# A change to a kernel

A Trainium2 kernel in Tile for eight cores. Each change is traced through the code before it is run; then its result is given, and at the end why.

## The inputs

From the reference program:

~~~python
kernel_name = 'mk_adj_preln_d2_adj_128_f04f2d'
~~~

The reference program's inputs, by name, type and shape, before any split over the cores:

~~~text
x: bfloat16 [8192, 128]
adj: bfloat16 [8192, 8192]
L0_gnn_W: bfloat16 [128, 128]
L0_gnn_b: bfloat16 [128]
L0_gnn_a_s: bfloat16 [128, 1]
L0_gnn_a_r: bfloat16 [128, 1]
L1_gnn_weight: bfloat16 [128, 128]
L1_gnn_bias: bfloat16 [128]
~~~

## The kernel

This version passes the check below.

~~~python
from contextlib import ExitStack
import concourse.bass as bass
from concourse import mybir
from concourse.kernels.custom_comms.mesh import tile_mesh_allgather_device
DT = mybir.dt
BF, F32, I32, U32 = DT.bfloat16, DT.float32, DT.int32, DT.uint32
ALU = mybir.AluOpType
AF = mybir.ActivationFunctionType
AX = mybir.AxisListType
PSUM = bass.MemoryType.PSUM
N, D, NC = 8192, 128, 8
HW = 132
GROUPS = [list(range(8))]
VT = [
    (0, 0, 8, 16, 0, 48, 0, 9),
    (0, 8, 16, 8, 24, 24, 3, 13),
    (0, 24, 32, 4, 24, 24, 7, 19),
    (0, 56, 64, 2, 24, 24, 12, 27),
    (0, 120, 8, 16, 0, 8, 19, 27),
    (1, 0, 128, 1, 48, 32, 0, 12),
    (2, 0, 128, 1, 48, 24, 0, 10),
    (3, 0, 128, 1, 32, 24, 0, 8),
    (4, 0, 128, 1, 32, 24, 0, 8),
    (5, 0, 128, 1, 32, 24, 0, 7),
    (6, 0, 128, 1, 32, 24, 0, 7),
    (7, 0, 128, 1, 32, 24, 0, 6),
]
NB = [27, 12, 10, 8, 8, 7, 7, 6]
GROUPED = ((1, 2), (4, 5), (6, 7), (3,), (0,))
SPARSE = (4, 5, 6, 7)
NT = 3
PIECES = {1: 0, 3: 2, 5: 4, 6: 6, 7: 7}
KP = 48
def input_shard_spec():
    return {}
def kernel(tc, ins, outs):
    nc = tc.nc
    x, adj, out = ins["x"], ins["adj"], outs[0]
    pid = nc.sync.partition_id()
    adj_c = adj[:, :].rearrange("(a c) j -> c a j", c=NC)
    x_c = x[:, :].rearrange("(a c) d -> c a d", c=NC)
    htab = nc.dram_tensor("htab", [N, HW], BF)
    o1tab = nc.dram_tensor("o1tab", [N, D], BF)
    def columns(tab):
        return tab[:, :].rearrange("(p k t) d -> p k t d", p=128, k=8)
    def gather_columns(dst, src):
        tile_mesh_allgather_device(tc, dst, src, "R (k a) t d -> S (a R) k t d", sizes={"k": 8, "a": 16},
                                   replica_groups=GROUPS)
    with ExitStack() as es:
        cst = es.enter_context(tc.tile_pool(name="cst", bufs=1))
        wk = es.enter_context(tc.tile_pool(name="wkX", bufs=1))
        psm = es.enter_context(tc.tile_pool(name="psm", bufs=1, space=PSUM))
        pab = es.enter_context(tc.tile_pool(name="pab", bufs=2, space=PSUM))
        pkw = es.enter_context(tc.tile_pool(name="pkw", bufs=2, space=PSUM))
        esb = es.enter_context(ExitStack())
        big = esb.enter_context(tc.tile_pool(name="big", bufs=1))
        at = [big.tile([128, 4, 64, 128], BF, name=f"at{h}") for h in range(2)]
        esA = esb.enter_context(ExitStack())
        pw = esA.enter_context(tc.tile_pool(name="wkA", bufs=1))
        W = pw.tile([128, D], BF, name="W")
        nc.sync.dma_start(W[:], ins["L0_gnn_W"][:, :])
        asr = pw.tile([128, 3], BF, name="asr")
        nc.sync.dma_start(asr[:, 0:1], ins["L0_gnn_a_s"][:, :])
        nc.sync.dma_start(asr[:, 1:2], ins["L0_gnn_a_r"][:, :])
        nc.sync.dma_start(asr[:, 2:3], ins["L0_gnn_b"][:].unsqueeze(1))
        xo = pw.tile([128, 8, D], BF, name="xo")
        nc.sync.dma_start(xo[:], x_c[bass.ds(pid, 1), :, :].rearrange("c (t p) d -> p (c t) d", p=128))
        W1 = cst.tile([128, D], BF, name="W1")
        nc.sync.dma_start(W1[:], ins["L1_gnn_weight"][:, :])
        bia = cst.tile([128, 1], BF, name="bia")
        nc.sync.dma_start(bia[:], ins["L1_gnn_bias"][:].unsqueeze(1))
        nat = [at[1][:, t, :, :].rearrange("p a b -> p (a b)") for t in range(NT)]
        for t in range(NT):
            nc.sync.dma_start(nat[t], adj_c[bass.ds(pid, 1), t * 128:(t + 1) * 128, :].rearrange("c a j -> (c a) j"))
        def transpose_rows(t):
            nc.sync.dma_start_transpose(
                at[t // 4][:, t % 4, :, :], adj_c[bass.ds(pid, 1), t * 128:(t + 1) * 128, :].rearrange("c a j -> (c a) j"))
        idf = pw.tile([128, 128], F32, name="idf")
        nc.vector.memset(idf[:], 1.0)
        nc.gpsimd.affine_select(idf[:], idf[:], pattern=[[-1, 128]], compare_op=ALU.is_equal, fill=0.0,
                                base=0, channel_multiplier=1)
        idb = cst.tile([128, 128], BF, name="idb")
        nc.vector.tensor_copy(idb[:], idf[:])
        onesb = cst.tile([128, 128], BF, name="onesb")
        nc.vector.memset(onesb[:], 1.0)
        onesf = pw.tile([128, 128], F32, name="onesf")
        nc.vector.memset(onesf[:], 1.0)
        half = cst.tile([128, 2], F32, name="half")
        nc.vector.memset(half[:, 0:1], -0.5)
        nc.vector.memset(half[:, 1:2], 0.5)
        pint = cst.tile([128, 1], I32, name="pint")
        nc.gpsimd.iota(pint[:], pattern=[[0, 1]], base=0, channel_multiplier=1)
        iri = pw.tile([128, 256], I32, name="iri", bufs=1)
        nc.gpsimd.iota(iri[:], pattern=[[1, 256]], base=0, channel_multiplier=0)
        ziw = pw.tile([128, KP + 128], I32, name="ziw", bufs=1)
        nc.gpsimd.iota(ziw[:], pattern=[[1, KP + 128]], base=128 - KP, channel_multiplier=0)
        wtp = psm.tile([128, 128], BF, name="wtp", tag="sm")
        nc.tensor.transpose(wtp[:], W[:], idb[:])
        Wx = cst.tile([128, 129], BF, name="Wx")
        nc.scalar.copy(Wx[:, 0:128], wtp[:])
        up = psm.tile([128, 2], F32, name="up", tag="sm")
        nc.tensor.matmul(up[:], lhsT=W[:], rhs=asr[:, 0:2], start=True, stop=True)
        us = cst.tile([128, 1], F32, name="us")
        nc.vector.tensor_copy(us[:], up[:, 0:1])
        nc.vector.tensor_copy(Wx[:, 128:129], up[:, 1:2])
        bx = cst.tile([1, 129], BF, name="bx")
        bp = psm.tile([1, 128], F32, name="bp", tag="sm")
        nc.tensor.matmul(bp[:], lhsT=asr[:, 2:3], rhs=idb[:], start=True, stop=True)
        nc.vector.tensor_copy(bx[:, 0:128], bp[:])
        cr3 = cst.tile([128, 3], F32, name="cr3")
        asf = cst.tile([128, 3], F32, name="asf")
        nc.vector.tensor_copy(asf[:], asr[:])
        nc.vector.tensor_scalar(cr3[:, 0:2], asf[:, 0:2], asf[:, 2:3], None, ALU.mult)
        nc.vector.tensor_copy(cr3[:, 2:3], up[:, 1:2])
        nc.vector.tensor_mul(cr3[:, 2:3], cr3[:, 2:3], cr3[:, 2:3])
        c3p = psm.tile([128, 3], F32, name="c3p", tag="sm")
        nc.tensor.matmul(c3p[:], lhsT=onesf[:], rhs=cr3[:], start=True, stop=True)
        c3 = cst.tile([128, 4], F32, name="c3")
        nc.vector.tensor_copy(c3[:, 0:3], c3p[:])
        nc.vector.tensor_copy(bx[:, 128:129], c3[0:1, 1:2])
        nc.vector.tensor_scalar(c3[:, 3:4], c3[:, 2:3], 128.0 * 1.02, None, ALU.mult)
        nc.gpsimd.tensor_tensor(c3[:, 3:4], c3[:, 3:4], half[:, 1:2], ALU.pow)
        nR = cst.tile([128, 4], F32, name="nR")
        nc.vector.tensor_scalar(nR[:, 0:1], c3[:, 3:4], c3[:, 1:2], -1.0, ALU.add, ALU.mult)
        nc.vector.tensor_scalar(nR[:, 1:2], nR[:, 0:1], 0.2, None, ALU.mult)
        nc.vector.tensor_scalar(nR[:, 2:3], nR[:, 0:1], 0.8, None, ALU.mult)
        nc.vector.tensor_sub(nR[:, 3:4], c3[:, 0:1], nR[:, 0:1])
        ovf = cst.tile([128, 5 * len(VT) + 1], F32, name="ovf")
        nc.vector.memset(ovf[:], 0.0)
        nc.vector.tensor_copy(ovf[:, 5 * len(VT):], c3[:, 3:4])
        def layernorm(pool, src, dst, nt):
            st = pool.tile([128, nt, 6], F32, name="st1", tag="st1")
            mv = pool.tile([128, nt, 2], F32, name="mv1", tag="mv1")
            for t in range(nt):
                nc.vector.bn_stats(st[:, t, :], src[:, t, :])
            for t in range(nt):
                nc.vector.bn_aggr(mv[:, t, :], st[:, t, :])
            rs = pool.tile([128, nt], F32, name="rs1", tag="rs1")
            nc.vector.tensor_scalar(rs[:], mv[:, :, 1], 1e-5, None, ALU.add)
            nc.gpsimd.tensor_tensor(rs[:], rs[:], half[:, 0:1].to_broadcast([128, nt]), ALU.pow)
            for t in range(nt):
                nc.vector.tensor_scalar(dst[:, t, :], src[:, t, :], mv[:, t, 0:1], rs[:, t:t + 1],
                                        ALU.subtract, ALU.mult)
        x2 = cst.tile([128, 8, D], F32, name="x2")
        nc.scalar.copy(x2[:], xo[:])
        hs = pw.tile([128, 8, HW], BF, name="hs")
        nc.vector.memset(hs[:, :, 128:132], 0.0)
        qr = pw.tile([128, 8, 2], F32, name="qr")
        e_own = cst.tile([128, 8], BF, name="e_own")
        e_bc = cst.tile([128, 8, 128], BF, name="e_bc")
        for g in range(0, 8, 4):
            ho = pw.tile([128, 4, D], F32, name="ho", tag="ho", bufs=2)
            layernorm(pw, xo[:, g:g + 4, :], ho, 4)
            hp_ = pab.tile([128, 4, 128], F32, name="hp_", tag="b")
            for t in range(4):
                nc.tensor.transpose(hp_[:, t, :], ho[:, t, :], idf[:])
            hoB = pw.tile([128, 4, 128], BF, name="hoB", tag="hoB", bufs=2)
            nc.scalar.activation(hoB[:], hp_[:], AF.Relu)
            hoT = pw.tile([128, 4, 128], F32, name="hoT", tag="hoT", bufs=2)
            nc.vector.tensor_scalar(hoT[:], hp_[:], 0.0, None, ALU.max)
            for i in range(0, 4, 2):
                hp = pab.tile([128, 2, 129], F32, name="hp", tag="a")
                for j in range(2):
                    nc.tensor.matmul(hp[:, j, :], lhsT=hoB[:, i + j, :], rhs=Wx[:], start=True, stop=False)
                    nc.tensor.matmul(hp[:, j, :], lhsT=onesb[0:1, :], rhs=bx[:], start=False, stop=True)
                t = g + i
                nc.scalar.activation(qr[:, t:t + 2, 0:1], hp[:, :, 128:129], AF.Exp, bias=nR[:, 1:2], scale=0.2)
                nc.scalar.activation(hs[:, t:t + 2, 129:130], hp[:, :, 128:129], AF.Exp, bias=nR[:, 2:3], scale=0.8)
                for j in range(2):
                    nc.vector.tensor_scalar(hs[:, t + j, 0:128], hp[:, j, 0:128], qr[:, t + j, 0:1], None, ALU.mult)
                nc.vector.tensor_copy(hs[:, t:t + 2, 128:129], qr[:, t:t + 2, 0:1])
            sp = psm.tile([128, 4, 128], F32, name="sp", tag="sm")
            nc.tensor.matmul(sp[:], lhsT=us[:].to_broadcast([128, 128]), rhs=hoT[:], start=True, stop=True)
            zz = pw.tile([128, 4, 128], F32, name="zz", tag="zz")
            nc.vector.tensor_scalar(zz[:], sp[:], nR[:, 3:4], 60.0, ALU.add, ALU.min)
            nc.scalar.activation(e_bc[:, g:g + 4, :], zz[:], AF.Exp, scale=0.8)
            spo = psm.tile([128, 4], F32, name="spo", tag="sm")
            for t in range(4):
                nc.tensor.matmul(spo[:, t:t + 1], lhsT=hoT[:, t, :], rhs=us[:], start=True, stop=True)
            zo = pw.tile([128, 4], F32, name="zo", tag="zo")
            nc.vector.tensor_scalar(zo[:], spo[:], nR[:, 3:4], 60.0, ALU.add, ALU.min)
            nc.scalar.activation(e_own[:, g:g + 4], zo[:], AF.Exp, scale=0.8)
        iorow = cst.tile([128, 128], BF, name="iorow")
        nc.vector.tensor_copy(iorow[:], iri[:, 0:128])
        iof = cst.tile([128, KP], F32, name="iof")
        nc.vector.tensor_copy(iof[:], iri[:, 0:KP])
        iof1 = cst.tile([128, KP], F32, name="iof1")
        nc.vector.tensor_scalar(iof1[:], iof[:], 1.0, None, ALU.add)
        firstc = cst.tile([128, KP], I32, name="firstc")
        nc.vector.tensor_scalar(firstc[:], iof[:], 0.0, 32.0, ALU.is_equal, ALU.mult)
        prow = cst.tile([128, 1], BF, name="prow")
        nc.vector.tensor_copy(prow[:], pint[:])
        iob1 = cst.tile([128, 1, 32], BF, name="iob1")
        nc.vector.tensor_scalar(iob1[:, 0, :], iri[:, 0:32], 1.0, None, ALU.add)
        zi = cst.tile([128, KP + 128], BF, name="zi")
        nc.vector.tensor_scalar(ziw[:], ziw[:], 127, None, ALU.bitwise_and)
        nc.vector.tensor_copy(zi[:], ziw[:])
        pm = pw.tile([128, 2], I32, name="pm", bufs=1)
        nc.vector.tensor_scalar(pm[:, 0:1], pint[:], 7, None, ALU.bitwise_and)
        nc.vector.tensor_scalar(pm[:, 1:2], pint[:], 3, None, ALU.logical_shift_right)
        pmf = pw.tile([128, 2], F32, name="pmf", bufs=1)
        nc.vector.tensor_copy(pmf[:], pm[:])
        e8 = pw.tile([128, 8], F32, name="e8", bufs=1)
        nc.vector.tensor_copy(e8[:], iri[:, 0:8])
        tb = cst.tile([128, 1, 8], F32, name="tb")
        nc.vector.tensor_scalar(tb[:, 0, :], e8[:], 64.0, 1.0, ALU.mult, ALU.add)
        p2 = pw.tile([128, 8], F32, name="p2", bufs=1)
        for b in range(8):
            nc.gpsimd.memset(p2[:, b:b + 1], float(1 << (13 + b)))
        maskc = cst.tile([128, 1, 8], I32, name="maskc")
        nc.vector.tensor_copy(maskc[:, 0, :], p2[:])
        sel8 = pw.tile([128, 8], F32, name="sel8", bufs=1)
        val = pw.tile([128, 1], F32, name="val", bufs=1)
        nc.vector.tensor_scalar(sel8[:], e8[:], pmf[:, 0:1], None, ALU.is_equal)
        nc.vector.tensor_mul(sel8[:], sel8[:], p2[:])
        nc.vector.reduce_sum(val[:], sel8[:], axis=AX.X)
        pk = cst.tile([128, 16], BF, name="pk")
        nc.vector.tensor_scalar(pk[:], iri[:, 0:16], pmf[:, 1:2], val[:], ALU.is_equal, ALU.mult)
        plo = cst.tile([1, 1, 16], BF, name="plo")
        nc.vector.tensor_scalar(plo[:, 0, :], iri[0:1, 0:16], 512.0, None, ALU.mult)
        wi = pw.tile([1, 2, 64], I32, name="wi")
        nc.vector.tensor_scalar(wi[:, 0, :], iri[0:1, 0:64], 3, None, ALU.logical_shift_right)
        nc.vector.tensor_scalar(wi[:, 1, :], iri[0:1, 0:64], 7, None, ALU.bitwise_and)
        phi = cst.tile([1, 64, 1], BF, name="phi")
        nc.vector.scalar_tensor_tensor(phi[:, :, 0], wi[:, 1, :], 8.0, wi[:, 0, :], ALU.mult, ALU.add)
        ioq = cst.tile([128, 144], BF, name="ioq")
        nc.vector.tensor_copy(ioq[:], iri[:, 0:144])
        zb = cst.tile([128, 128], BF, name="zb")
        nc.vector.memset(zb[:], 0.0)
        tri = {}
        for S in (1, 2, 4, 8, 16):
            sh = S.bit_length() - 1
            us_ = pw.tile([128, 1], I32, name="us_", tag="us_")
            nc.vector.tensor_scalar(us_[:], pint[:], sh, None, ALU.logical_shift_right)
            uf = pw.tile([128, 1], F32, name="uf", tag="uf")
            nc.vector.tensor_copy(uf[:], us_[:])
            vsi = pw.tile([128, 128], I32, name="vsi", tag="vsi")
            nc.vector.tensor_scalar(vsi[:], iri[:, 0:128], sh, None, ALU.logical_shift_right)
            vf = pw.tile([128, 128], BF, name="vf", tag="vf")
            nc.vector.tensor_copy(vf[:], vsi[:])
            for nm, op in (("lt", ALU.is_gt), ("le", ALU.is_ge)):
                m = cst.tile([128, 128], BF, name=f"tri{nm}{S}")
                nc.vector.tensor_scalar(m[:], vf[:], uf[:], None, op)
                tri[nm, S] = m
        Hs = big.tile([128, 8, 8, HW], BF, name="Hs", tag="hs")
        gather_columns(Hs[:], hs[:])
        for t in range(NT):
            for q in range(8):
                tp = pab.tile([128, 8, 128], BF, name="tp", tag="b")
                for j in range(8):
                    nc.tensor.transpose(tp[:, j, :], nat[t][:, (q * 8 + j) * 128:(q * 8 + j + 1) * 128], idb[:])
                nc.scalar.copy(at[0][:, t, q * 8:q * 8 + 8, :], tp[:])
        for t in range(NT, 8):
            transpose_rows(t)
        nc.sync.dma_start(columns(htab), Hs[:])
        esA.close()
        esA = esb.enter_context(ExitStack())
        wl = esA.enter_context(tc.tile_pool(name="wkL", bufs=1))
        rho = wl.tile([128, 8, 8], F32, name="rho")
        nc.scalar.copy(rho[:], Hs[:, :, :, 129])
        neg1 = wl.tile([128, 1], F32, name="neg1")
        nc.vector.memset(neg1[:], -1.0)
        h2o = wl.tile([128, 8, D], BF, name="h2o", tag="ho")
        wb = wk.tile([128, 1024], BF, name="wb")
        def add_pos(ps, us, S):
            k, n = 16 // S, len(range(64)[us])
            nc.tensor.matmul(ps, lhsT=onesb[0:1, :], rhs=phi[:, us, :].to_broadcast([1, n, k]), start=True, stop=False)
            nc.tensor.matmul(ps, lhsT=onesb[0:1, :], rhs=plo[:, :, ::S].to_broadcast([1, n, k]), start=False, stop=False)
        def pack(t, h, pos):
            kw = pkw.tile([128, 512], F32, name="kw", tag="kw")
            if pos:
                add_pos(kw[:], slice(h, 64, 2), 1)
            for u in range(32):
                nc.tensor.matmul(kw[:, u * 16:u * 16 + 16], lhsT=at[t // 4][:, t % 4, 2 * u + h, :], rhs=pk[:],
                                 start=not pos, stop=(not pos) or u == 31)
            return kw
        def top8s(src, F, K, dst, work):
            cur = src
            for r in range(K // 8):
                nc.vector.max(dst[:, 8 * r:8 * r + 8], cur)
                if r < K // 8 - 1:
                    nx = cur if work is None or r else work
                    nc.vector.match_replace(nx, dst[:, 8 * r:8 * r + 8], cur, 0.0)
                    cur = nx
        def slots(v, kws):
            t, r0, n, S, Wk, K, lo, hi = VT[v]
            F = 1024 // S
            Wn = Wk or F
            ki = wk.tile([128, Wn, 1], I32, name="ki", tag="ki", bufs=2)
            if Wk:
                ws = wk.tile([128, Wk], F32, name="ws", tag="ws", bufs=2)
                n = Wk // len(kws)
                for h, kw in enumerate(kws):
                    wrk = wk.tile([128, F // len(kws)], F32, name="mr", tag="mrw", bufs=2)
                    top8s(kw(), F // len(kws), n, ws[:, h * n:(h + 1) * n], wrk[:])
                nc.vector.tensor_copy(ovf[:, 5 * v:5 * v + len(kws)], ws[:, n - 1::n])
                nc.vector.tensor_copy(ki[:, :, 0], ws[:])
            else:
                nc.vector.tensor_copy(ki[:, :, 0], kws[0]())
            bits = wk.tile([128, Wn, 8], I32, name="bits", tag="bits", bufs=1)
            nc.vector.tensor_tensor(bits[:], ki[:].to_broadcast([128, Wn, 8]), maskc[:].to_broadcast([128, Wn, 8]),
                                    ALU.bitwise_and)
            kp = wk.tile([128, Wn, 1], I32, name="kp", tag="kp", bufs=2)
            nc.vector.tensor_scalar(kp[:], ki[:], 8191, None, ALU.bitwise_and)
            kf = wk.tile([128, Wn, 1], F32, name="kf", tag="kf", bufs=2)
            if S == 1:
                nc.vector.tensor_copy(kf[:], kp[:])
            else:
                nc.vector.tensor_scalar(kf[:], kp[:], hub[v][1][:, 0:1], None, ALU.add)
            tv = wk.tile([128, Wn, 8], F32, name="tv", tag="tv", bufs=1)
            nc.vector.tensor_tensor(tv[:], kf[:].to_broadcast([128, Wn, 8]), tb[:].to_broadcast([128, Wn, 8]), ALU.add)
            kk = wk.tile([128, Wn, 8], F32, name="kk", tag="kk", bufs=2)
            nc.vector.scalar_tensor_tensor(kk[:], bits[:], 1.0, tv[:], ALU.min, ALU.mult)
            vs = wk.tile([128, K], F32, name="vs", tag="vs", bufs=2)
            top8s(kk[:].rearrange("p w b -> p (w b)"), Wn * 8, K, vs[:], None)
            nc.vector.tensor_copy(ovf[:, 5 * v + 2:5 * v + 3], vs[:, K - 1:K])
            return vs
        hub = {}
        offs = cst.tile([128, len(VT), 4], F32, name="offs")
        def make_hub(v):
            t, r0, n, S, Wk, K, lo, hi = VT[v]
            ci = wk.tile([128, 3], I32, name="ci", tag="ci", bufs=2)
            nc.vector.tensor_scalar(ci[:, 0:1], pint[:], S - 1, None, ALU.bitwise_and)
            nc.vector.tensor_scalar(ci[:, 1:2], pint[:], S.bit_length() - 1, None, ALU.logical_shift_right)
            nc.vector.tensor_scalar(ci[:, 2:3], pint[:], 1 - r0, S, ALU.add, ALU.mult)
            sc = wk.tile([128, 3], F32, name="sc", tag="sc", bufs=2)
            nc.vector.tensor_copy(sc[:], ci[:])
            nc.vector.tensor_scalar(sc[:, 0:1], sc[:, 0:1], 512.0, None, ALU.mult)
            rb = wk.tile([128, 1], BF, name="rb", tag="rb", bufs=2)
            nc.vector.tensor_scalar(rb[:], sc[:, 1:2], float(r0), None, ALU.add)
            m = wk.tile([128, 144], BF, name="mat", tag="mat", bufs=2)
            nc.vector.tensor_scalar(m[:], ioq[:], sc[:, 2:3], None, ALU.is_equal)
            hub[v] = (m, sc, rb)
        def compact(v, vs, E, first, last):
            t, r0, n, S, Wk, K, lo, hi = VT[v]
            nb = hi - lo
            cnt = wk.tile([128, 1], F32, name="cnt", tag="cnt", bufs=2)
            valid = wk.tile([128, K], F32, name="valid", tag="valid", bufs=2)
            nc.vector.tensor_scalar(valid[:], vs[:], 0.0, 0.0, ALU.is_gt, ALU.add, accum_out=cnt[:])
            cb = wk.tile([128, 1], BF, name="cb", tag="cb", bufs=2)
            nc.vector.tensor_copy(cb[:], cnt[:])
            op = psm.tile([128, 4], F32, name="op", tag="sm")
            for j, w_ in enumerate((tri["lt", 1], tri["lt", S], tri["le", S], onesb)):
                nc.tensor.matmul(op[:, j:j + 1], lhsT=w_[:], rhs=cb[:], start=True, stop=True)
            off = offs[:, v, :]
            if first:
                nc.vector.tensor_copy(off, op[:])
            else:
                nc.vector.tensor_scalar(off, op[:], offs[:, v - 1, 3:4], None, ALU.add)
            ti = wk.tile([128, 3, K], I32, name="ti", tag="ti", bufs=2)
            nc.vector.tensor_scalar(ti[:, 0, :], vs[:], -1.0, 0.0, ALU.add, ALU.max)
            nc.vector.tensor_scalar(ti[:, 1, :], ti[:, 0, :], 31, None, ALU.bitwise_and)
            nc.vector.tensor_scalar(ti[:, 2, :], ti[:, 0, :], 5, None, ALU.logical_shift_right)
            Vc = wk.tile([128, 4, K], BF, name="Vc", tag="Vc", bufs=2)
            nc.vector.tensor_copy(Vc[:, 0, :], ti[:, 2, :])
            fl = wk.tile([128, K], F32, name="fl", tag="fl", bufs=2)
            f2 = wk.tile([128, K], F32, name="f2", tag="f2", bufs=2)
            if S == 1:
                nc.vector.tensor_tensor(fl[:], ti[:, 1, :], firstc[:, 0:K], ALU.add)
                nc.vector.tensor_scalar(f2[:], iof1[:, 0:K], cnt[:], None, ALU.is_equal)
            else:
                d = wk.tile([128, 2], F32, name="d", tag="d", bufs=2)
                nc.vector.tensor_scalar(d[:], off[:, 1:3], off[:, 0:1], None, ALU.subtract)
                nc.vector.tensor_scalar(fl[:], iof[:, 0:K], d[:, 0:1], 32.0, ALU.is_equal, ALU.mult)
                nc.vector.tensor_add(fl[:], fl[:], ti[:, 1, :])
                nc.vector.tensor_scalar(f2[:], iof1[:, 0:K], d[:, 1:2], None, ALU.is_equal)
            nc.vector.scalar_tensor_tensor(Vc[:, 1, :], f2[:], 64.0, fl[:], ALU.mult, ALU.add)
            nc.vector.tensor_copy(Vc[:, 2, :], (prow if S == 1 else hub[v][2])[:].to_broadcast([128, K]))
            nv = 3
            if t in SPARSE:
                nv = 4
                nc.vector.tensor_copy(Vc[:, 3, :], e_own[:, t:t + 1].to_broadcast([128, K]))
            pi = wk.tile([128, 2, K], I32, name="pi", tag="pi", bufs=2)
            nc.vector.tensor_scalar(pi[:, 0, :], iof[:, 0:K], off[:, 0:1], None, ALU.add)
            nc.vector.tensor_scalar(pi[:, 1, :], pi[:, 0, :], 7, None, ALU.logical_shift_right)
            bk = wk.tile([128, K, 1], BF, name="bk", tag="bk", bufs=2)
            nc.vector.scalar_tensor_tensor(bk[:, :, 0], pi[:, 1, :], float(1 - lo), valid[:], ALU.add, ALU.mult)
            om = wk.tile([128, 1], I32, name="om", tag="om", bufs=2)
            nc.vector.tensor_scalar(om[:], pi[:, 0, 0:1], 127, None, ALU.bitwise_and)
            omf = wk.tile([128, 1], F32, name="omf", tag="omf", bufs=2)
            nc.vector.tensor_copy(omf[:], om[:])
            Z = wk.tile([128, KP + 128], BF, name="Z", tag="Z", bufs=2)
            nc.vector.tensor_scalar(Z[:], zi[:], omf[:], None, ALU.is_equal)
            bo = wk.tile([128, 1, nb, K], BF, name="bo", tag="bo")
            nc.vector.tensor_tensor(bo[:, 0], bk[:].rearrange("p k o -> p o k").to_broadcast([128, nb, K]),
                                    iob1[:, :, 0:nb].rearrange("p o b -> p b o").to_broadcast([128, nb, K]), ALU.is_equal)
            rh = wk.tile([128, nv, nb, K], BF, name="rh", tag="rh")
            nc.vector.tensor_tensor(rh[:], bo[:].to_broadcast([128, nv, nb, K]),
                                    Vc[:, 0:nv, :].unsqueeze(2).to_broadcast([128, nv, nb, K]), ALU.mult)
            if first:
                nc.tensor.matmul(E[:], lhsT=zb[:, 0:128], rhs=zb[:, 0:nv * NB[t]], start=True, stop=False)
            for k in range(K):
                nc.tensor.matmul(E[:, :, lo:hi], lhsT=Z[:, KP - k:KP - k + 128], rhs=rh[:, :, :, k],
                                 start=False, stop=last and k == K - 1)
        co = {}
        for t in sum(GROUPED, ()):
            co[t] = sum(NB[u] for u in co)
        ne = sum(NB)
        EE = cst.tile([128, 4, ne], F32, name="EE")
        idxa = cst.tile([128, ne], U32, name="idxa")
        nsta = cst.tile([128, ne], BF, name="nsta")
        lsta = cst.tile([128, ne], F32, name="lsta")
        idx = {t: idxa[:, co[t]:co[t] + NB[t]] for t in co}
        rid = {t: EE[:, 2, co[t]:co[t] + NB[t]] for t in co}
        ee = {t: EE[:, 3, co[t]:co[t] + NB[t]] for t in co}
        nst = {t: nsta[:, co[t]:co[t] + NB[t]] for t in co}
        lst = {t: lsta[:, co[t]:co[t] + NB[t]] for t in co}
        def unpack(g):
            a = co[g[0]]
            n = sum(NB[t] for t in g)
            lo = wk.tile([128, 3, n], I32, name="lo", tag="lo", bufs=1)
            nc.vector.tensor_copy(lo[:, 0, :], EE[:, 1, a:a + n])
            nc.vector.tensor_scalar(lo[:, 1, :], lo[:, 0, :], 31, None, ALU.bitwise_and)
            nc.vector.scalar_tensor_tensor(idxa[:, a:a + n], EE[:, 0, a:a + n], 32.0, lo[:, 1, :], ALU.mult, ALU.add)
            nc.vector.tensor_scalar(lo[:, 2, :], lo[:, 0, :], 32, None, ALU.bitwise_and)
            nc.vector.tensor_scalar(nsta[:, a:a + n], lo[:, 2, :], 0.0, None, ALU.is_equal)
            nc.vector.tensor_scalar(lsta[:, a:a + n], lo[:, 0, :], 64.0, None, ALU.is_ge)
        acc = {}
        def extract(v):
            t, r0, n, S, Wk, K, lo, hi = VT[v]
            F = 1024 // S
            if S == 1:
                kws = [lambda h=h: pack(t, h, True)[:] for h in range(2)]
            else:
                if v == 0:
                    for h in range(2):
                        nc.scalar.copy(wb[:].rearrange("p (u h l) -> p h u l", h=2, l=16)[:, h],
                                       pack(0, h, False)[:].rearrange("p (u l) -> p u l", l=16))
                make_hub(v)
                def hubwords():
                    kw = pkw.tile([128, 512], F32, name="kwh", tag="kw")
                    add_pos(kw[:, 0:F], slice(0, 64), S)
                    wv = wb[:].rearrange("p (w s) -> p s w", s=S)
                    for s in range(S):
                        nc.tensor.matmul(kw[:, 0:F], lhsT=hub[v][0][:, S - s:S - s + 128], rhs=wv[:, s, :],
                                         start=False, stop=s == S - 1)
                    return kw[:, 0:F]
                kws = [hubwords]
            first = v == 0 or VT[v - 1][0] != t
            last = v == len(VT) - 1 or VT[v + 1][0] != t
            if first:
                acc[t] = psm.tile([128, 4 if t in SPARSE else 3, NB[t]], F32, name="E", tag="E")
            vs = slots(v, kws)
            compact(v, vs, acc[t], first, last)
            if last:
                nc.vector.tensor_copy(EE[:, 0:4 if t in SPARSE else 3, co[t]:co[t] + NB[t]], acc[t][:])
                for g in GROUPED:
                    if g[-1] == t:
                        unpack(g)
        def layer1(h, jts, h2s, o1p):
            for jt in jts:
                for i in range(2):
                    nc.tensor.matmul(o1p[i][:], lhsT=h2s[:, h, jt % 8, jt // 8, :], rhs=at[i][:, :, 32 * h + jt, :],
                                     start=h == 0 and jt == 0, stop=h == 1 and jt == 31)
        def layer0(h, hooks):
            num = [pab.tile([128, 2, 129], F32, name=f"num{i}", tag="a") for i in range(2)]
            for jt in range(64):
                if jt in hooks:
                    extract(hooks[jt])
                T = wl.tile([128, 4, 128], BF, name="T", tag="T", bufs=5)
                nc.scalar.activation(T[:], e_bc[:, 4 * h:4 * h + 4, :], AF.Relu, bias=neg1[:],
                                     scale=rho[:, jt % 8, jt // 8:jt // 8 + 1])
                wt = wl.tile([128, 4, 128], BF, name="wt", tag="wt", bufs=5)
                (nc.gpsimd if jt % 4 else nc.vector).tensor_tensor(wt[:], T[:], at[h][:, :, jt, :], ALU.mult)
                for t in range(4):
                    o = num[t // 2][:, t % 2, :]
                    Hj = Hs[:, jt % 8, jt // 8, 0:129]
                    nc.tensor.matmul(o, lhsT=at[h][:, t, jt, :], rhs=Hj, start=jt == 0 and t % 2 == 0, stop=False,
                                     skip_group_check=True)
                    nc.tensor.matmul(o, lhsT=wt[:, t, :], rhs=Hj, start=False, stop=jt == 63 and t % 2 == 1,
                                     skip_group_check=True)
            for t in range(4):
                residual(4 * h + t, num[t // 2][:, t % 2, :])
        def residual(t, num):
            rd = wl.tile([128, 1], F32, name="rd", tag="rd", bufs=2)
            nc.vector.reciprocal(rd[:], num[:, 128:129])
            nc.vector.scalar_tensor_tensor(x2[:, t, :], num[:, 0:128], rd[:], x2[:, t, :], ALU.mult, ALU.add)
        def layer0_sparse(t):
            nb = NB[t]
            num = pab.tile([128, 129], F32, name="nums", tag="a")
            for b0 in range(0, nb, 4):
                g = min(4, nb - b0)
                G = wl.tile([128, 4, HW], BF, name="G", tag="G", bufs=4)
                for b in range(g):
                    nc.gpsimd.indirect_dma_start(
                        out=G[:, b, :], out_offset=None, in_=htab[:, :],
                        in_offset=bass.IndirectOffsetOnAxis(ap=idx[t][:, b0 + b:b0 + b + 1], axis=0))
                w1 = wl.tile([128, 4], F32, name="w1", tag="w1", bufs=2)
                nc.vector.tensor_tensor(w1[:, 0:g], ee[t][:, b0:b0 + g], G[:, 0:g, 129], ALU.mult)
                nc.vector.tensor_scalar(w1[:, 0:g], w1[:, 0:g], 1.0, None, ALU.max)
                for b in range(g):
                    oh = wl.tile([128, 128], BF, name="oh", tag="oh", bufs=4)
                    nc.vector.tensor_scalar(oh[:], iorow[:], rid[t][:, b0 + b:b0 + b + 1], w1[:, b:b + 1],
                                            ALU.is_equal, ALU.mult)
                    nc.tensor.matmul(num[:], lhsT=oh[:], rhs=G[:, b, 0:129], start=b0 + b == 0, stop=b0 + b == nb - 1)
            residual(t, num)
        def finish0(h, h2s):
            hb = wl.tile([128, 4, D], BF, name="hb", tag="T", bufs=5)
            layernorm(wl, x2[:, 4 * h:4 * h + 4, :], hb, 4)
            hop = pab.tile([128, 4, 128], BF, name="hop2", tag="a")
            for t in range(4):
                nc.tensor.transpose(hop[:, t, :], hb[:, t, :], idb[:])
            hT = wl.tile([128, 4, 128], BF, name="hT", tag="wt", bufs=5)
            nc.scalar.activation(hT[:], hop[:], AF.Relu)
            h2p = pab.tile([128, 4, 128], F32, name="h2p", tag="a")
            for t in range(4):
                nc.tensor.matmul(h2p[:, t, :], lhsT=hT[:, t, :], rhs=W1[:], start=True, stop=True)
            nc.scalar.copy(h2o[:, 4 * h:4 * h + 4, :], h2p[:])
            gather_columns(h2s[:, h], h2o[:, 4 * h:4 * h + 4, :])
        bia_f = cst.tile([128, 1], F32, name="bia_f")
        nc.scalar.copy(bia_f[:], bia[:])
        extract(5)
        extract(6)
        layer0(0, {2: 8, 12: 9, 28: 10, 44: 11})
        h2s = big.tile([128, 2, 8, 4, D], BF, name="h2s", tag="hs")
        finish0(0, h2s)
        o1p = [pab.tile([128, 4, 128], F32, name=f"o1p{i}", tag="b") for i in range(2)]
        for t in SPARSE:
            layer0_sparse(t)
        layer1(0, range(32), h2s, o1p)
        finish0(1, h2s)
        layer1(1, range(32), h2s, o1p)
        o1T = wl.tile([128, 8, 128], BF, name="o1T", tag="ho")
        o1o = wl.tile([128, 8, 128], BF, name="o1o")
        for i in range(2):
            nc.scalar.activation(o1T[:, 4 * i:4 * i + 4, :], o1p[i][:], AF.Relu, bias=bia_f[:])
            tpo = pab.tile([128, 4, 128], BF, name="tpo", tag="a")
            for t in range(4):
                nc.tensor.transpose(tpo[:, t, :], o1T[:, 4 * i + t, :], idb[:])
            nc.vector.tensor_copy(o1o[:, 4 * i:4 * i + 4, :], tpo[:])
        gather_columns(columns(o1tab), o1o[:])
        for v in (7, 0, 1, 2, 3, 4):
            extract(v)
        esA.close()
        wc = esb.enter_context(tc.tile_pool(name="wkC", bufs=2))
        fin = wc.tile([128, 8, D], BF, name="fin", bufs=1)
        blk = 0
        order = (1, 2, 4, 5, 6, 3, 0, 7)
        for n_, t in enumerate(order):
            nb = NB[t]
            pool = pab.tile([128, 128], F32, name="pool", tag="b")
            prev = None
            for b0 in range(0, nb, 4):
                g = min(4, nb - b0)
                blk += 1
                G = wc.tile([128, 4, D], BF, name="GM", tag="GM", bufs=5)
                gT = pab.tile([128, 4, 128], BF, name="gT", tag="a")
                ns = psm.tile([128, 4, 128], F32, name="ns", tag="sm")
                for b in range(g):
                    nc.tensor.matmul(ns[:, b, :], lhsT=nst[t][:, b0 + b:b0 + b + 1].to_broadcast([128, 128]), rhs=idb[:],
                                     start=True, stop=True)
                nss = wc.tile([128, 4, 128], BF, name="nss", tag="nss", bufs=2)
                nc.scalar.copy(nss[:, 0:g, :], ns[:, 0:g, :])
                for b in range(g):
                    nc.gpsimd.indirect_dma_start(
                        out=G[:, b, :], out_offset=None, in_=o1tab[:, :],
                        in_offset=bass.IndirectOffsetOnAxis(ap=idx[t][:, b0 + b:b0 + b + 1], axis=0))
                    nc.tensor.transpose(gT[:, b, :], G[:, b, :], idb[:])
                sc = wc.tile([128, 4, 128], BF, name="scn", tag="scn")
                nc.vector.tensor_tensor_scan(
                    sc[:, 0:g, :].rearrange("p b e -> p (b e)"), nss[:, 0:g, :].rearrange("p b e -> p (b e)"),
                    gT[:, 0:g, :].rearrange("p b e -> p (b e)"), 0.0 if prev is None else prev, ALU.mult, ALU.max)
                prev = sc[:, g - 1, 127:128]
                if blk % 2:
                    bT = psm.tile([128, 4, 128], BF, name="bT", tag="E")
                else:
                    bT = pkw.tile([128, 4, 128], BF, name="bT", tag="kw")
                sb = wc.tile([128, 4, 128], BF, name="sb", tag="sb")
                for b in range(g):
                    nc.tensor.transpose(bT[:, b, :], sc[:, b, :], idb[:])
                for b in range(g):
                    nc.scalar.activation(sb[:, b, :], bT[:, b, :], AF.Copy, scale=lst[t][:, b0 + b:b0 + b + 1])
                for b in range(g):
                    oe = wc.tile([128, 128], BF, name="oe", tag="oe", bufs=6)
                    nc.vector.tensor_scalar(oe[:], iorow[:], rid[t][:, b0 + b:b0 + b + 1], None, ALU.is_equal)
                    nc.tensor.matmul(pool[:], lhsT=oe[:], rhs=sb[:, b, :], start=b0 + b == 0, stop=b0 + b == nb - 1)
            nc.vector.tensor_add(fin[:, n_, :], x2[:, t, :], pool[:])
            if n_ in PIECES:
                a = PIECES[n_]
                ev = wc.tile([128, 8, n_ + 1 - a, D], BF, name="ev", tag="ev")
                tile_mesh_allgather_device(tc, ev[:], fin[:, a:n_ + 1, :], "R p t d -> S p R t d", replica_groups=GROUPS)
                for m in range(a, n_ + 1):
                    u = order[m]
                    nc.sync.dma_start(
                        out[u * 1024:(u + 1) * 1024, :].rearrange("(p c) d -> p c d", c=8), ev[:, :, m - a, :])
~~~

## The check

Each version is built for the chip and then run in the instruction-level simulator with its race detector on. The run must end, and the outputs must be finite and agree with the reference within bounds. A version can fail by a data race, a semaphore race, a deadlock, NaN or inf, wrong values, a read of memory that it has not written, or a refusal by the build. The simulator fills memory that was never written with NaN and refuses most reads of bytes that still belong to an earlier tile. Tile gives a tile its slot at its first write; tiles of one tag take their slots in the order in which the code first writes them, while other ready work may be reordered; a deadlock over slots is found when the kernel is built.

## Change 1, to the kernel above

~~~diff
--- before.py
+++ after.py
@@ -26,8 +26,9 @@
     (7, 0, 128, 1, 32, 24, 0, 6),
 ]
 NB = [27, 12, 10, 8, 8, 7, 7, 6]
-GROUPED = ((1, 2), (4, 5), (6, 7), (3,), (0,))
-SPARSE = (4, 5, 6, 7)
+GROUPED = ((1,), (2, 3), (4, 5), (6, 7), (0,))
+SPARSE = (1, 2, 3, 4, 5, 6, 7)
+PARTS = ((0, 1, 2, 3, 4), (5, 6, 7))
 NT = 3
 PIECES = {1: 0, 3: 2, 5: 4, 6: 6, 7: 7}
 KP = 48
@@ -147,7 +148,7 @@
         nc.vector.memset(hs[:, :, 128:132], 0.0)
         qr = pw.tile([128, 8, 2], F32, name="qr")
         e_own = cst.tile([128, 8], BF, name="e_own")
-        e_bc = cst.tile([128, 8, 128], BF, name="e_bc")
+        e_bc = cst.tile([128, 128], BF, name="e_bc")
         for g in range(0, 8, 4):
             ho = pw.tile([128, 4, D], F32, name="ho", tag="ho", bufs=2)
             layernorm(pw, xo[:, g:g + 4, :], ho, 4)
@@ -169,11 +170,12 @@
                 for j in range(2):
                     nc.vector.tensor_scalar(hs[:, t + j, 0:128], hp[:, j, 0:128], qr[:, t + j, 0:1], None, ALU.mult)
                 nc.vector.tensor_copy(hs[:, t:t + 2, 128:129], qr[:, t:t + 2, 0:1])
-            sp = psm.tile([128, 4, 128], F32, name="sp", tag="sm")
-            nc.tensor.matmul(sp[:], lhsT=us[:].to_broadcast([128, 128]), rhs=hoT[:], start=True, stop=True)
-            zz = pw.tile([128, 4, 128], F32, name="zz", tag="zz")
-            nc.vector.tensor_scalar(zz[:], sp[:], nR[:, 3:4], 60.0, ALU.add, ALU.min)
-            nc.scalar.activation(e_bc[:, g:g + 4, :], zz[:], AF.Exp, scale=0.8)
+            if g == 0:
+                sp = psm.tile([128, 128], F32, name="sp", tag="sm")
+                nc.tensor.matmul(sp[:], lhsT=us[:].to_broadcast([128, 128]), rhs=hoT[:, 0, :], start=True, stop=True)
+                zz = pw.tile([128, 128], F32, name="zz", tag="zz")
+                nc.vector.tensor_scalar(zz[:], sp[:], nR[:, 3:4], 60.0, ALU.add, ALU.min)
+                nc.scalar.activation(e_bc[:], zz[:], AF.Exp, scale=0.8)
             spo = psm.tile([128, 4], F32, name="spo", tag="sm")
             for t in range(4):
                 nc.tensor.matmul(spo[:, t:t + 1], lhsT=hoT[:, t, :], rhs=us[:], start=True, stop=True)
@@ -447,30 +449,27 @@
                 for g in GROUPED:
                     if g[-1] == t:
                         unpack(g)
-        def layer1(h, jts, h2s, o1p):
-            for jt in jts:
-                for i in range(2):
-                    nc.tensor.matmul(o1p[i][:], lhsT=h2s[:, h, jt % 8, jt // 8, :], rhs=at[i][:, :, 32 * h + jt, :],
-                                     start=h == 0 and jt == 0, stop=h == 1 and jt == 31)
-        def layer0(h, hooks):
-            num = [pab.tile([128, 2, 129], F32, name=f"num{i}", tag="a") for i in range(2)]
-            for jt in range(64):
-                if jt in hooks:
-                    extract(hooks[jt])
-                T = wl.tile([128, 4, 128], BF, name="T", tag="T", bufs=5)
-                nc.scalar.activation(T[:], e_bc[:, 4 * h:4 * h + 4, :], AF.Relu, bias=neg1[:],
-                                     scale=rho[:, jt % 8, jt // 8:jt // 8 + 1])
-                wt = wl.tile([128, 4, 128], BF, name="wt", tag="wt", bufs=5)
-                (nc.gpsimd if jt % 4 else nc.vector).tensor_tensor(wt[:], T[:], at[h][:, :, jt, :], ALU.mult)
-                for t in range(4):
-                    o = num[t // 2][:, t % 2, :]
+        def layer1(part, h2s):
+            n = len(PARTS[part])
+            for m, t in enumerate(PARTS[part]):
+                for k in range(8):
+                    for i in range(2):
+                        nc.tensor.matmul(o1p[i][:], lhsT=h2s[:, k, m, :], rhs=at[i][:, :, 8 * t + k, :],
+                                         start=t == 0 and k == 0, stop=t == 7 and k == 7)
+        def layer0_dense():
+            num = pab.tile([128, 129], F32, name="num", tag="a")
+            for j0 in range(0, 64, 4):
+                T = wl.tile([128, 4, 128], BF, name="T", tag="T", bufs=4)
+                for jt in range(j0, j0 + 4):
+                    nc.scalar.activation(T[:, jt - j0, :], e_bc[:], AF.Relu, bias=neg1[:],
+                                         scale=rho[:, jt % 8, jt // 8:jt // 8 + 1])
+                wt = wl.tile([128, 4, 128], BF, name="wt", tag="wt", bufs=4)
+                nc.gpsimd.tensor_tensor(wt[:], T[:], at[0][:, 0, j0:j0 + 4, :], ALU.mult)
+                for jt in range(j0, j0 + 4):
                     Hj = Hs[:, jt % 8, jt // 8, 0:129]
-                    nc.tensor.matmul(o, lhsT=at[h][:, t, jt, :], rhs=Hj, start=jt == 0 and t % 2 == 0, stop=False,
-                                     skip_group_check=True)
-                    nc.tensor.matmul(o, lhsT=wt[:, t, :], rhs=Hj, start=False, stop=jt == 63 and t % 2 == 1,
-                                     skip_group_check=True)
-            for t in range(4):
-                residual(4 * h + t, num[t // 2][:, t % 2, :])
+                    nc.tensor.matmul(num[:], lhsT=at[0][:, 0, jt, :], rhs=Hj, start=jt == 0, stop=False)
+                    nc.tensor.matmul(num[:], lhsT=wt[:, jt - j0, :], rhs=Hj, start=False, stop=jt == 63)
+            residual(0, num)
         def residual(t, num):
             rd = wl.tile([128, 1], F32, name="rd", tag="rd", bufs=2)
             nc.vector.reciprocal(rd[:], num[:, 128:129])
@@ -494,32 +493,39 @@
                                             ALU.is_equal, ALU.mult)
                     nc.tensor.matmul(num[:], lhsT=oh[:], rhs=G[:, b, 0:129], start=b0 + b == 0, stop=b0 + b == nb - 1)
             residual(t, num)
-        def finish0(h, h2s):
-            hb = wl.tile([128, 4, D], BF, name="hb", tag="T", bufs=5)
-            layernorm(wl, x2[:, 4 * h:4 * h + 4, :], hb, 4)
-            hop = pab.tile([128, 4, 128], BF, name="hop2", tag="a")
-            for t in range(4):
-                nc.tensor.transpose(hop[:, t, :], hb[:, t, :], idb[:])
-            hT = wl.tile([128, 4, 128], BF, name="hT", tag="wt", bufs=5)
-            nc.scalar.activation(hT[:], hop[:], AF.Relu)
-            h2p = pab.tile([128, 4, 128], F32, name="h2p", tag="a")
-            for t in range(4):
-                nc.tensor.matmul(h2p[:, t, :], lhsT=hT[:, t, :], rhs=W1[:], start=True, stop=True)
-            nc.scalar.copy(h2o[:, 4 * h:4 * h + 4, :], h2p[:])
-            gather_columns(h2s[:, h], h2o[:, 4 * h:4 * h + 4, :])
+        def finish0(part, h2s):
+            a, n = PARTS[part][0], len(PARTS[part])
+            hb = wl.tile([128, n, D], BF, name="hb", tag="hb")
+            layernorm(wl, x2[:, a:a + n, :], hb, n)
+            for c in range(0, n, 4):
+                g = min(4, n - c)
+                hop = pab.tile([128, 4, 128], BF, name="hop2", tag="a")
+                for t in range(g):
+                    nc.tensor.transpose(hop[:, t, :], hb[:, c + t, :], idb[:])
+                hT = wl.tile([128, 4, 128], BF, name="hT", tag="hT", bufs=2)
+                nc.scalar.activation(hT[:, 0:g, :], hop[:, 0:g, :], AF.Relu)
+                h2p = pab.tile([128, 4, 128], F32, name="h2p", tag="a")
+                for t in range(g):
+                    nc.tensor.matmul(h2p[:, t, :], lhsT=hT[:, t, :], rhs=W1[:], start=True, stop=True)
+                nc.scalar.copy(h2o[:, a + c:a + c + g, :], h2p[:, 0:g, :])
+            gather_columns(h2s, h2o[:, a:a + n, :])
         bia_f = cst.tile([128, 1], F32, name="bia_f")
         nc.scalar.copy(bia_f[:], bia[:])
-        extract(5)
-        extract(6)
-        layer0(0, {2: 8, 12: 9, 28: 10, 44: 11})
-        h2s = big.tile([128, 2, 8, 4, D], BF, name="h2s", tag="hs")
-        finish0(0, h2s)
+        layer0_dense()
+        hflat = big.tile([128, 64 * D], BF, name="h2s", tag="hs")
+        cut = 8 * len(PARTS[0]) * D
+        h2s = [hflat[:, 0:cut].rearrange("p (k t d) -> p k t d", k=8, d=D),
+               hflat[:, cut:].rearrange("p (k t d) -> p k t d", k=8, d=D)]
         o1p = [pab.tile([128, 4, 128], F32, name=f"o1p{i}", tag="b") for i in range(2)]
-        for t in SPARSE:
-            layer0_sparse(t)
-        layer1(0, range(32), h2s, o1p)
-        finish0(1, h2s)
-        layer1(1, range(32), h2s, o1p)
+        for part, tiles in enumerate(PARTS):
+            for t in tiles:
+                if t:
+                    extract(t + 4)
+            for t in tiles:
+                if t:
+                    layer0_sparse(t)
+            finish0(part, h2s[part])
+            layer1(part, h2s[part])
         o1T = wl.tile([128, 8, 128], BF, name="o1T", tag="ho")
         o1o = wl.tile([128, 8, 128], BF, name="o1o")
         for i in range(2):
@@ -529,13 +535,13 @@
                 nc.tensor.transpose(tpo[:, t, :], o1T[:, 4 * i + t, :], idb[:])
             nc.vector.tensor_copy(o1o[:, 4 * i:4 * i + 4, :], tpo[:])
         gather_columns(columns(o1tab), o1o[:])
-        for v in (7, 0, 1, 2, 3, 4):
+        for v in range(5):
             extract(v)
         esA.close()
         wc = esb.enter_context(tc.tile_pool(name="wkC", bufs=2))
         fin = wc.tile([128, 8, D], BF, name="fin", bufs=1)
         blk = 0
-        order = (1, 2, 4, 5, 6, 3, 0, 7)
+        order = (1, 2, 3, 4, 5, 6, 0, 7)
         for n_, t in enumerate(order):
             nb = NB[t]
             pool = pab.tile([128, 128], F32, name="pool", tag="b")
~~~

### Trace

1. The diff, hunk by hunk.
 - Constants: `GROUPED` becomes `((1,), (2, 3), (4, 5), (6, 7), (0,))`, `SPARSE` gains 1, 2, 3, and `PARTS = ((0, 1, 2, 3, 4), (5, 6, 7))` is new. These steer `co`, `unpack`, the `nv` of `compact`, and the width of the `E` tile.
 - `e_bc` shrinks from [128, 8, 128] to [128, 128].
 - `sp`, `zz` and the Exp into `e_bc` run only for `g == 0`, on `hoT[:, 0, :]`.
 - `layer1` takes a part and indexes `at[i][:, :, 8 * t + k, :]`. `layer0` becomes `layer0_dense`, for row tile 0 only, with tags `T` and `wt` at four buffers and `num` in tag `a`.
 - `finish0` works on a part of 5 or 3 tiles, with new tags `hb` and `hT`.
 - The driver: `hflat` in tag `hs` is cut into two views. Each part extracts, runs the sparse tiles, finishes and runs `layer1`.
 - The tail extracts `range(5)`, and `order` becomes (1, 2, 3, 4, 5, 6, 0, 7).

2. `e_bc`. The reader is `nc.scalar.activation(T[:, jt - j0, :], e_bc[:], AF.Relu, ...)`. The writer at `g == 0` uses `hoT[:, 0, :]`, which is row tile 0. `layer0_dense` uses `at[0][:, 0, ...]`, also row tile 0, so data and tile agree. The sparse tiles take their factor from `e_own`, still written for all eight columns. Closed.

3. `layer0_dense` by hand. At j0 = 0, four activations fill `T[:, 0..3, :]`, then one GpSimd multiply takes `at[0][:, 0, 0:4, :]`, shape [128, 4, 128], into `wt`. All operands are in SBUF, which GpSimd may read. Eight matmuls follow, and only jt = 0's first has `start`. At j0 = 32 none starts. At j0 = 60, jt = 63's second matmul stops. `num` has 129 fp32 columns, 516 bytes, inside one 2 KiB bank, and it is the only group in its tile. `residual(0, num)` reads it after the stop. Closed.

4. Does `hflat` overwrite `Hs` too early? Tag `hs` has one buffer. The first write to `hflat` is the gather in `finish0(0, ...)`. `Hs` is read by the rho copy, the store to `htab` and `layer0_dense`, all earlier in the code; later sparse tiles read `htab`. Sizes: `cut = 8 * 5 * 128 = 5120`, leaving 3072 = 8 · 3 · 128. The views are [128, 8, 5, 128] and [128, 8, 3, 128], matching `h2o[:, 0:5, :]` and `h2o[:, 5:8, :]`. Closed.

5. `layer1`. The removed code used block 32h + jt with k = jt % 8 and local tile jt // 8, which is 8t + k for global t. The new one uses 8t + k with `h2s[:, k, m, :]`, the same pairing. Start falls at t = 0, k = 0 and stop at t = 7, k = 7. The two `o1p` tiles hold both `b` slots throughout; no other `b` tile is first written until `pool`. Closed.

6. `finish0` chunks. Part 0 has n = 5, so c = 0 gives g = 4 and c = 4 gives g = 1; part 1 has one chunk of 3. `hop2` and `h2p` are written and read over 0:g only. Nothing unwritten is read here.

7. Accumulator widths. For t = 1, `E` is [128, 4, 12], 48 columns, and `zb[:, 0:48]` lies inside 128. `Vc` has four rows and row 3 is filled when `t in SPARSE`. Closed.

8. Space. `rh` for v = 5 grows to 4 · 12 · 32 · 2 = 3072 bytes from a former maximum of 3 · 9 · 48 · 2 = 2592, so +480. `T` and `wt` drop 1024 each, `e_bc` drops 1792, `hb` adds 1280 and `hT` 2048. The net in the wkL phase is 480 − 2048 − 1792 + 3328 = −32 bytes, before a few tens for the `layernorm` statistics at five tiles instead of four. Growth is negligible.

9. Who writes `idx[t]` before `layer0_sparse(t)` reads it? The reader is `ap=idx[t][:, b0 + b:b0 + b + 1]` in the indirect DMA. The only writer of `idxa` is `unpack`, called from `extract` by `if g[-1] == t: unpack(g)`.
 Part 0 calls `extract(t + 4)` for t = 1, 2, 3, 4:
 - extract(5), t = 1: group (1,) ends in 1, so `unpack` writes `idxa[:, 0:12]`.
 - extract(6), t = 2: no group ends in 2.
 - extract(7), t = 3: group (2, 3) ends in 3, so columns 12:30 are written.
 - extract(8), t = 4: group (4, 5) ends in 5, so no unpack runs.
 Then `layer0_sparse` runs for 1, 2, 3 and 4. With `co[4] = 12 + 10 + 8 = 30` and `NB[4] = 8`, the last call reads `idxa[:, 30:38]`.

10. Could another line fill columns 30:38 first? `extract(9)` (t = 5) triggers `unpack((4, 5))` with a = 30, n = 15, but it stands in part 1, after `layer0_sparse(4)`, `finish0(0, ...)` and `layer1(0, ...)`. Tile orders that later write behind the earlier read, so reordering cannot move it ahead. No memset touches `idxa`, and it sits in the one-buffer `cst` pool under its own name. Its slot exists already through `unpack((1,))`, so nothing blocks the read. `rid[4]` and `ee[4]` are slices of `EE`, written by the copy under `if last:`; only the unpacked index is missing. The suspicion stands.

11. What the read does. The indices for tile 4 are never-written bytes, filled by the simulator with a NaN pattern. Taken as U32, such a pattern is far above the 8192 rows of `htab`. The gather therefore both reads unwritten memory and addresses out of bounds.

12. Remaining places. In part 1, extract(9) to extract(11) cover t = 5, 6, 7, so groups (4, 5) and (6, 7) are unpacked before their sparse calls. The tail's `range(5)` covers t = 0 and group (0,). In `order`, `PIECES` still cuts the eight positions as 0–1, 2–3, 4–5, 6 and 7, and the output row uses `order[m]`. These close.

13. Weighing. One fault is found, certain on every schedule: the parts split after tile 4 while the unpack group (4, 5) spans that split. It is met at the first gather of `layer0_sparse(4)`, before any output is formed, so wrong values or NaN in an output would come only later. The forecast is a failure by a read of unwritten index memory, with out-of-bounds rows as its immediate consequence.

Verdict before the run: it reads memory that it has not written, or goes out of bounds (chance of passing: 3 in 100).

### Result

The version read memory that it had not written, or went out of bounds.

~~~text
concourse.bass_interp.WorkerFailure: Worker process crashed during simulation: 1 (exit code 1), 2 (exit code 1), 3 (exit code 1), 4 (exit code 1), 5 (exit code 1), 6 (exit code 1), 7 (exit code 1), 8 (exit code 1)
Worker 1 raised RuntimeError: Attempt to read data for sbuf tensor idxa_687 (id: 107) accessed memory that's uninitialized
(The other workers' errors are in this exception's `raised`, and on stderr.)
~~~

## Trying a fix

Steps 9 to 11 found this fault: `idxa_687` in worker 1's message is the tile `idxa`, whose columns 30:38 `layer0_sparse(4)` reads before `unpack((4, 5))` runs in part 1. A repair can close tile 4's group inside part 0; splitting that group keeps `PARTS` and every column offset.

~~~diff
--- before.py
+++ after.py
@@ -27,5 +27,5 @@
 ]
 NB = [27, 12, 10, 8, 8, 7, 7, 6]
-GROUPED = ((1,), (2, 3), (4, 5), (6, 7), (0,))
+GROUPED = ((1,), (2, 3), (4,), (5,), (6, 7), (0,))
 SPARSE = (1, 2, 3, 4, 5, 6, 7)
 PARTS = ((0, 1, 2, 3, 4), (5, 6, 7))
~~~

`extract(8)` now ends group (4,) and writes columns 30:38 before the first gather of tile 4; `extract(9)` writes 38:45. The flattened order stays 1 to 7, then 0, so `co` is unchanged, and `lo` needs no more than its 27 columns. What remains is hidden behind the stop: padded entries have `rid` 0 and weight 1 in `layer0_sparse`, now in three more tiles, and the five-tile gather has not run yet. Neither looks likely to break the check. Chance of passing: 77 in 100.

The patched version passed the check.

The run confirms that splitting the group ends the refused read, and the check passes, in the simulator only; the patched version was not run on a chip. The patch cures the fault. It gives up the joint unpack of tiles 4 and 5, which is now two calls of `unpack`. Moving `extract(9)` ahead of the sparse calls of part 0 would be another place. The padded entries that the forecast names were not tested alone.

## Why change 1 failed

The deciding rule comes from the code: `unpack` runs only under `if g[-1] == t:`, so a group's last tile must be extracted before any member is gathered.

The passing kernel extracted tiles 4 to 7 through the hooks 8 to 11 of `layer0` before any sparse call, which protected its group `(4, 5)`.

On a chip (not run) the gather would take leftover bytes as row numbers of `htab`: wrong rows, or an invalid address.

The trace in hindsight. The forecast before the first run was right, by the right cause. Step 9 decided it, and step 10 closed the alternative that `extract(9)` could fill those columns first.

Recounts agree: 12 + 10 + 8 = 30, n = 15 for the group `(4, 5)`, `cut` 5120 with 3072 left, and the net of −32 bytes in step 8.

The first result settles that the build accepts the version and that a read of `idxa` is refused. Step 11's rows beyond `htab` rest on the fill pattern as an index; the run stopped on the uninitialized read, so that consequence is not run. Steps 3 to 7 gain support from the patched version, which passed, in the simulator only.

To carry over. When a change regroups a batched decode or splits its consumers into phases, list for each phase which groups have reached their last member before the first consumer of any member.
